# A change to a kernel

A Trainium2 kernel in raw Bass. Each change is traced through the code before it is run; then its result is given, and at the end why.

## The inputs

From the reference program:

~~~python
kernel_name = 'mk_prb_d1_jaxref_r4_b4ee80'
~~~

The reference program's inputs, by name, type and shape:

~~~text
L0_attn_x: float32 [2, 2048, 256]
L0_attn_Wq: float32 [256, 256]
L0_attn_Wk: float32 [256, 256]
L0_attn_Wv: float32 [256, 256]
L0_attn_Wo: float32 [256, 256]
L0_attn_bo: float32 [256]
L0_ffn_router_w: float32 [8, 256]
L0_ffn_expert_w1: float32 [8, 1024, 256]
L0_ffn_expert_w2: float32 [8, 256, 1024]
~~~

## The kernel

This version passes the check below. Parts that the changes do not touch are left out, as marked.

~~~python
from contextlib import ExitStack
import concourse.bass as bass
from concourse import mybir
ALU = mybir.AluOpType
ACT = mybir.ActivationFunctionType
F32 = mybir.dt.float32
F16 = mybir.dt.float16
I32 = mybir.dt.int32
AX = mybir.AxisListType.X
P = 128
B, SEQ, D = 2, 2048, 256
TOK = B * SEQ
NT = TOK // P
NW = SEQ // P
HEADS, LH, DH = 16, 4, 16
GD = (HEADS - LH) * DH
LD = LH * DH
KC = D // P
E, F, TOPK = 8, 1024, 2
FC = F // P
G = 2 * P
NG = (TOK * TOPK + E * (G - 1)) // G
NB = G // P * NG
PAD = P
BIG = 3.0e38
XS, WS, HS, AS = 256.0, 64.0, 16.0, 64.0
QS = 16.0
UN_XW, UN_AW, UN_HW = 1 / (XS * WS), 1 / (AS * WS), 1 / (HS * WS)
CQ, CK, CR, CV = 0, GD, 2 * GD, 2 * GD + E
NTOKC = CV + D
GA, GB = 128, 64
CTX = GA + 1 + GB + 1
VC = LD + CTX
DS = bass.ds
def block_kernel(nc, x, wq, wk, wv, wo, bo, rwt, w1c, w2c, out):
    with ExitStack() as ctx:
        def sb(name, shape, dt=F32):
            return ctx.enter_context(nc.sbuf_tensor(name, shape, dt))
        def sem(name):
            return ctx.enter_context(nc.semaphore(name))
        def pair(name, shape, dt=F32):
            return [sb(f"{name}{b}", shape, dt) for b in range(2)]
        xn_rows = nc.dram_tensor("xn_rows", (TOK + PAD, D), F32).ap()
        w1h, w1l = sb("w1h", [P, E * KC * F], F16), sb("w1l", [P, E * KC * F], F16)
        w2h, w2l = sb("w2h", [P, E * FC * D], F16), sb("w2l", [P, E * FC * D], F16)
        stage = pair("stage", [P, F])
        wtok = [sb(f"wtok{n}", [P, KC, NTOKC], F16) for n in "hl"]
        wqk = [sb(f"wqk{n}", [P, KC, 2, LH, 2, DH], F16) for n in "hl"]
        wout = [sb(f"wout{n}", [P, KC, D], F16) for n in "hl"]
        ident = sb("ident", [P, P])
# ... lines 51 to 55 left out
        xin, xn, xb = pair("xin", [P, D]), pair("xn", [P, D]), pair("xb", [P, D])
# ... lines 57 to 64 left out
        ss, pt = sb("ss", [P, LH, 2 * P]), sb("pt", [P, LH, 2, P])
        spare = pair("spare", [P, LH, 2 * P])
# ... lines 67 to 71 left out
        attn, res = pair("attn", [P, D]), pair("res", [P, D])
        rows_from, rows_to = pair("rows_from", [P, 2], I32), pair("rows_to", [P, 2], I32)
        ath, atl = pair("ath", [P, D], F16), pair("atl", [P, D], F16)
        bank = [ctx.enter_context(nc.psum_tensor(f"bank{n}", [P, 512], F32)) for n in range(8)]
        def view(t, off, *shape, dt=F32):
            n = 1
            for m in shape:
                n *= m
            flat = t[:].rearrange("p a b -> p (a b)") if len(t.shape) == 3 else (
                t[:].rearrange("p a b c -> p (a b c)") if len(t.shape) == 4 else t[:])
            if dt is F16:
                ap = flat[:, off:off + n // 2].bitcast(F16)
            else:
                ap = flat[:, off:off + n]
                if dt is not F32:
                    ap = ap.bitcast(dt)
            names = "abcd"[:len(shape)]
            if len(shape) == 1:
                return ap
            return ap.rearrange(f"p ({' '.join(names)}) -> p {' '.join(names)}",
                                **{c: m for c, m in zip(names[:-1], shape[:-1])})
        small = spare[1]
        c0 = 0
# ... lines 95 to 133 left out
        with nc.Block() as block:
            @block.sync
            def _(sp):
                for b in range(2):
                    sp.dma_start(xin[b][:], x[b * SEQ:b * SEQ + P, :]).then_inc(x_loaded[b], 16)
                for name, w in (("q", wq), ("k", wk), ("v", wv), ("o", wo)):
                    sp.dma_start(wsrc[name], w.rearrange("(k p) n -> p k n", p=P)).then_inc(got_w, 16)
                sp.dma_start(rsrc, rwt.rearrange("(k p) n -> p k n", p=P)).then_inc(got_w, 16)
                sp.dma_start(bias[:], bo.partition_broadcast(P)).then_inc(got_c, 16)
                for m, w in enumerate((w1c, w2c)):
                    sp.dma_start(stage[m][:], w[0:P, :]).then_inc(w_loaded[m], 16)
                sp.wait_ge(zeroed, 1)
                sp.dma_start(xn_rows[TOK:TOK + PAD, :], zero_rows).then_inc(padded, 16)
                sp.dma_start(out[TOK:TOK + PAD, :], zero_rows).then_inc(padded, 16)
                sp.wait_ge(got_c, 16)
                sp.wait_ge(padded, 32)
            @block.gpsimd
            def _(pool):
                pool.memset(ident[:], 0.0).then_inc(pool_const, 1)
                pool.memset(causal[:, 0:2 * P], 0.0).then_inc(pool_const, 1)
                pool.memset(causal[:, 2 * P:3 * P], BIG).then_inc(pool_const, 1)
                pool.memset(ctx_mask[:], 1.0).then_inc(pool_const, 1)
                pool.memset(minus_half[:], -0.5).then_inc(pool_const, 1)
                pool.memset(low_row[:], -QS * UN_XW).then_inc(pool_const, 1)
                pool.wait_ge(pool_const, 6)
                pool.affine_select(out=ident[:], in_=ident[:], compare_op=ALU.not_equal, fill=1.0, base=0,
                                   pattern=[[-1, P]], channel_multiplier=1).then_inc(pool_const, 1)
                pool.affine_select(out=causal[:, P:2 * P], in_=causal[:, P:2 * P], compare_op=ALU.is_ge,
                                   fill=BIG, base=0, pattern=[[-1, P]], channel_multiplier=1).then_inc(pool_const, 1)
                step = 8
                for c0, width in ((0, GA), (GA + 1, GB)):
                    v = ctx_mask[:, c0:c0 + width].rearrange("p (h e) -> p h e", e=DH)
                    for base, mult, sign in ((0, 1, -DH), (DH - 1, -1, DH)):
                        pool.wait_ge(pool_const, step)
                        pool.affine_select(out=v, in_=v, compare_op=ALU.is_ge, fill=0.0, base=base,
                                           pattern=[[sign, width // DH], [0, DH]],
                                           channel_multiplier=mult).then_inc(pool_const, 1)
                        step += 1
                for base, mult, sign in ((-DH, 1, -32), (31, -1, 32)):
                    pool.wait_ge(pool_const, step)
                    pool.affine_select(out=low_row[:, 0:LH], in_=low_row[:, 0:LH], compare_op=ALU.is_ge, fill=0.0,
                                       base=base, pattern=[[sign, LH]], channel_multiplier=mult).then_inc(pool_const, 1)
                    step += 1
                pool.memset(sm["one"], 1.0)
                for name, pattern, base, mult in (("order", [-1, E], E, 0), ("jiota", [1, NG], 0, 0),
                                                  ("pcol", [0, 1], 0, 1), ("tok", [P, NT], -TOK, 1)):
                    ins = pool.iota(sm[name], pattern=[pattern], base=base, channel_multiplier=mult,
                                    allow_small_or_imprecise_dtypes=True)
                ins.then_inc(pool_const, 1)
                pool.wait_ge(s["veps_in"], 1)
                pool.tensor_tensor(rstd[0][:], veps[0][:], minus_half[:], ALU.pow).then_inc(s["rstd_in"], 1)
            @block.scalar
            def _(act):
                act.wait_ge(got_w, 80)
                for dst, src in jobs:
                    act.activation(dst(0), src, ACT.Copy, scale=WS).then_inc(w_hi, 1)
            @block.vector
            def _(dve):
                for b in range(2):
                    dve.memset(kt[b][:], 0.0).then_inc(zeroed, 1)
                    dve.memset(val[b][1][:, 0:LD], 0.0)
                    dve.memset(cum[b][:], 0.0)
                    dve.memset(ke[b][:, GD:D], 0.0)
                    for odd in range(2):
                        dve.memset(val[b][odd][:, LD + GA:LD + GA + 1], 1.0)
                        dve.memset(val[b][odd][:, VC - 1:VC], 1.0)
                dve.wait_ge(x_loaded[0], 16)
                dve.bn_stats(stats[0][:], xin[0][:]).then_inc(s["stats_in"], 1)
                dve.wait_ge(s["stats_in"], 1)
                dve.bn_aggr(mv[0][:], stats[0][:]).then_inc(s["aggregated"], 1)
                dve.wait_ge(s["aggregated"], 1)
                dve.tensor_scalar(veps[0][:], mv[0][:, 1:2], 1e-5, None, ALU.add).then_inc(s["veps_in"], 1)
                dve.wait_ge(s["rstd_in"], 1)
                dve.tensor_scalar(xn[0][:], xin[0][:], mv[0][:, 0:1], rstd[0][:], ALU.subtract,
                                  ALU.mult).then_inc(s["xn_in"], 1)
                for c, (dst, src) in enumerate(jobs):
                    dve.wait_ge(w_hi, c + 1)
                    dve.scalar_tensor_tensor(out=dst(1), in0=src, scalar=WS, in1=dst(0),
                                             op0=ALU.mult, op1=ALU.subtract).then_inc(w_lo, 1)
                dve.wait_ge(pool_const, 14)
                dve.tensor_reduce(low_row[:, LH:LH + 1], low_row[:, 0:LH], AX, ALU.add)
                dve.wait_ge(w_lo, len(jobs))
                for b in range(2):
                    dve.memset(qs[b][:, GD:D], 0.0)
        def stepper(eng, name, first):
            value = eng.alloc_register(name)
            eng.reg_mov(value, first)
            def wait(semaphore, written_out=None):
                if written_out is not None:
                    eng.wait_ge(semaphore, written_out)
                else:
                    eng.wait_ge(semaphore, value)
                    eng.reg_add(value, value, 1)
            return wait
        class Step:
            def __init__(self, eng, i, b, u=None):
                self.eng, self.i, self.b, self.u = eng, i, b, i % 2 if u is None else u
            def has(self, off):
                return not isinstance(self.i, int) or 0 <= 2 * self.i + self.b + off < NT
            def last(self, n):
                return isinstance(self.i, int) and 2 * self.i + self.b == NT + n
            def row(self, off):
                return (self.b + off) % 2
# ... lines 237 to 244 left out
            def wait(self, semaphore, off):
                c = self.b + off + 1
                if isinstance(self.i, int):
                    if 2 * self.i + c > 0:
                        self.eng.wait_ge(semaphore, 2 * self.i + c)
                else:
                    self.eng.wait_ge(semaphore, 2 * self.i + c)
            def wait_dma(self, semaphores, off):
                k = self.window(off) + 1
                if not isinstance(k, int) or k > 0:
                    self.eng.wait_ge(semaphores[self.row(off)], 16 * k)
        HEAD = 4
        def tile_stepper(eng, name, off):
            wait = stepper(eng, name, HEAD + off + 1)
            return lambda semaphore, t: wait(semaphore, 2 * t.i + t.b + off + 1 if isinstance(t.i, int) else None)
        def steps(eng, emit):
            for t in range(HEAD):
                emit(Step(eng, t // 2, t % 2))
            with eng.Fori(HEAD // 4, (NT - 4) // 4) as n:
                for t in range(4):
                    emit(Step(eng, 2 * n + t // 2, t % 2, t // 2))
            for t in range(NT - 4, NT + 3):
                emit(Step(eng, t // 2, t % 2))
        def three(pe, dst, lhs, rhs, chunks):
            terms = [(k, a, c) for k in chunks for a, c in ((0, 0), (0, 1), (1, 0))]
            for n, (k, a, c) in enumerate(terms):
                ins = pe.matmul(dst, lhs(a, k), rhs(c, k), start=(n == 0), stop=(n == len(terms) - 1))
            return ins
        b_xnt, b_tok0, b_tok1, b_s, b_ctx, b_att, b_out = bank[0], bank[1], bank[2], bank[3:5], bank[5], bank[6], bank[7]
        TE = NT * E
# ... lines 275 to 277 left out
        both = view(spare[0], TE, NT, E, dt=F16)
# ... lines 279 to 281 left out
        nbk, nbi, incb, offb = view(xb[0], 0, E), view(xb[0], E, E, dt=I32), view(xb[0], 2 * E, E), view(xb[0], 3 * E, E)
        cmp = view(ss, 0, NG, E)
        CH, MB = 2, 4
# ... lines 285 to 287 left out
        slot_row = view(xn[0], 0, NB, dt=I32)
        slot_gate = view(xn[0], NB, NB)
        expert_of = view(xn[1], 0, NG, dt=I32)
# ... lines 291 to 309 left out
        def route_values(pool):
            val = sm["val"].rearrange("p t c v -> p (t c) v")
            pool.wait_ge(val_in, 1)
            with pool.Fori(0, NT * TOPK // CH // MB) as i:
                for m in range(MB):
# ... lines 315 to 317 left out
                    pool.tensor_tensor(blk_vals[m][:, 0, :, :], onehot_blk[m][:, 0:1, :].to_broadcast([P, 2, NB]),
                                       val[:, col, :].rearrange("p c v -> p (c v)").unsqueeze(2)
                                       .to_broadcast([P, 2, NB]), ALU.mult).then_inc(vals_in, 1)
        def route_act(act):
            act.wait_ge(gate_exp, 1)
# ... lines 323 to 334 left out
        def route_counts(pe):
# ... lines 336 to 339 left out
            pe.matmul(bank[0][:, 0:TE], tri, flat, start=True, stop=True)
            pe.matmul(bank[1][:, 0:TE], ones16, flat, start=True, stop=True).then_inc(counted, 1)
        def route_tables(pe):
            pe.wait_ge(zeros_in, 1)
# ... lines 344 to 355 left out
        done = [0]
        def then(dve, ins):
            done[0] += 1
            ins.then_inc(routed, 1)
            dve.wait_ge(routed, done[0])
        def per_token(ap):
            return ap.unsqueeze(2).to_broadcast([P, NT, E])
        def per_expert(ap):
            return ap.unsqueeze(1).to_broadcast([P, NT, E])
        def route_top2(dve):
# ... lines 366 to 375 left out
            pick(rest, sm["m2"], oh2)
            dve.tensor_tensor(both, oh1, oh2, ALU.add).then_inc(both_in, 1)
            dve.tensor_tensor(sm["dn"], sm["m2"], sm["m1"], ALU.subtract).then_inc(gate_exp, 1)
        def route_slots(dve):
# ... lines 380 to 393 left out
            then(dve, dve.tensor_tensor(rank, bank[0][:, 0:TE].rearrange("p (t e) -> p t e", e=E),
                                   excl.rearrange("p e t -> p t e"), ALU.add))
            then(dve, dve.tensor_scalar(nbi, incl[:, :, NT - 1], float(G - 1), None, ALU.add))
            then(dve, dve.tensor_scalar(nbi, nbi, 8, None, ALU.arith_shift_right))
            then(dve, dve.tensor_copy(nbk, nbi))
            then(dve, dve.tensor_tensor_scan(incb, sm["one"][:, 0:E], nbk, 0.0, ALU.mult, ALU.add))
            then(dve, dve.tensor_tensor(offb, incb, nbk, ALU.subtract))
# ... lines 401 to 434 left out
        with nc.Block() as block:
            @block.sync
            def _(sp):
                def load_x(t, off):
                    sp.dma_start(xin[t.row(off)][:], x[DS(t.first_row(off), P), :]).then_inc(x_loaded[t.row(off)], 16)
                def load_weights(t, off):
                    m, w = t.row(off), (w1c, w2c)[t.row(off)]
                    sp.dma_start(stage[m][:], w[DS(t.window(off) * P, P), :]).then_inc(w_loaded[m], 16)
                def store_xn(t, off):
                    b = t.row(off)
                    t.wait(s["xn_in"], off)
                    sp.dma_start(xn_rows[DS(t.first_row(off), P), :], xn[b][:]).then_inc(xn_stored[b], 16)
                def step(t):
                    if t.has(-3):
                        b = t.row(-3)
                        t.wait(s["res_in"], -3)
                        sp.dma_start(out[DS(t.first_row(-3), P), :], res[b][:]).then_inc(res_stored[b], 16)
                    if t.has(-2):
                        b = t.row(-2)
                        t.wait(s["res_in"], -4)
                        sp.dma_start(xb[b][:], x[DS(t.first_row(-2), P), :]).then_inc(xb_loaded[b], 16)
                    if t.has(1):
                        store_xn(t, 1)
                    if t.has(3):
                        load_x(t, 3)
                    if t.has(2):
                        t.wait(s["stage_lo"], 0)
                        load_weights(t, 2)
                first = Step(sp, 0, 0)
                store_xn(first, 0)
                load_x(first, 2)
                steps(sp, step)
                for b in range(2):
                    sp.wait_ge(xn_stored[b], 16 * NW)
                    sp.wait_ge(res_stored[b], 16 * NW)
            @block.gpsimd
            def _(pool):
                wait_hi = tile_stepper(pool, "hi_value", 0)
                def step(t):
                    if t.has(-1):
                        b = t.row(-1)
                        t.wait(s["kexp_in"], -1)
                        pool.tensor_tensor(ke[b][:, 0:GD], ke[b][:, 0:GD], krelu[b][:], ALU.add).then_inc(s["ke_in"], 1)
                    if t.has(1):
                        rstd_of(t, 1)
                    if t.has(-2):
                        b = t.row(-2)
                        t.wait(s["new_in"], -2)
                        t.wait(s["att_ps"], -2)
                        pool.tensor_tensor(cum[b][:], cum0[b][:], new1[b][:], ALU.add).then_inc(s["cum_in"], 1)
                        if t.last(1):
                            route_constants(pool)
                        t.wait_dma(xb_loaded, -2)
                        pool.tensor_tensor(xb[b][:], xb[b][:], bias[:], ALU.add).then_inc(s["xb_in"], 1)
                    if t.has(0):
                        m = t.row(0)
                        hi, lo = ((w1h, w1l), (w2h, w2l))[m]
                        wait_hi(s["stage_hi"], t)
                        pool.tensor_scalar(stage[m][:], stage[m][:], WS, 1.0, ALU.mult, ALU.mult).then_inc(s["stage_up"], 1)
                        t.wait(s["stage_up"], 0)
                        pool.tensor_tensor(lo[:, DS(t.window(0) * F, F)], stage[m][:], hi[:, DS(t.window(0) * F, F)],
                                           ALU.subtract).then_inc(s["stage_lo"], 1)
                def rstd_of(t, off):
                    b = t.row(off)
                    t.wait(s["veps_in"], off)
                    pool.tensor_tensor(rstd[b][:], veps[b][:], minus_half[:], ALU.pow).then_inc(s["rstd_in"], 1)
                steps(pool, step)
                route_values(pool)
# ... lines 503 to 669 left out
            def _(dve):
# ... lines 671 to 702 left out
                def step(t):
                    if t.has(-3):
# ... lines 705 to 708 left out
                        dve.scalar_tensor_tensor(out=res[b][:], in0=b_out[:, D:2 * D], scalar=UN_AW, in1=xb[b][:],
                                                 op0=ALU.mult, op1=ALU.add).then_inc(s["res_in"], 1)
                    if t.has(0):
                        b = t.row(0)
# ... lines 713 to 732 left out
                    if t.has(-1):
# ... lines 734 to 740 left out
                        t.wait(s["new0_in"], -1)
                        dve.tensor_tensor(cum0[b][:], cum[b][:], new0[b][:], ALU.add).then_inc(s["cum0_in"], 1)
                    if t.has(-2):
                        b = t.row(-2)
# ... lines 745 to 747 left out
                    if t.has(-1):
                        b = t.row(-1)
                        t.wait(s["cum0_in"], -1)
                        dve.tensor_scalar(den[b][:, :, 1], cum0[b][:, GA:CTX:GB + 1], 1e-6, None,
                                          ALU.add).then_inc(s["den_in"], 1)
                    if t.has(1):
                        normed(t, 1)
# ... lines 755 to 792 left out
                    if t.has(0):
                        b = t.row(0)
                        t.wait(s["qexp_in"], 0)
                        dve.tensor_reduce(qsum[b][:], heads(qs[b][:, 0:GD]), AX, ALU.add).then_inc(s["qsum_in"], 1)
                        t.wait(s["qsum_in"], 0)
                        dve.reciprocal(qrec[b][:], qsum[b][:]).then_inc(s["qrec_in"], 1)
# ... lines 799 to 806 left out
                        route_slots(dve)
                steps(dve, step_or_route)
                route_onehots(dve)
        H = G // P
        FQ = FC // 4
        bX, bH, bY = bank[0], bank[1:5], bank[5:7]
        xg = [[xin[0], xin[1]], [xb[0], xb[1]]]
        yg = [[res[0], res[1]], [attn[0], attn[1]]]
        xh = [view(stage[0], m * D, KC, G, dt=F16) for m in range(2)]
        xl = [view(stage[0], (2 + m) * D, KC, G, dt=F16) for m in range(2)]
        hid = [view(buf, q * FQ * G, FQ * G) for buf in (ss, small) for q in range(2)]
        hh, hl = view(pt, 0, FC, G, dt=F16), view(spare[0], 0, FC, G, dt=F16)
        names = ("xgt xgh_in xgl_in h0 h1 h2 h3 hid0 hid1 hid2 hid3 hh0 hh1 hh2 hh3 hl0 hl1 hl2 hl3 "
                 "y_ps0 y_ps1 y_in0 y_in1 from_in to_in").split()
        e = {n: sem("e_" + n) for n in names}
        gathered = [sem(f"gathered{m}") for m in range(2)]
        scattered = [sem(f"scattered{m}") for m in range(2)]
        def groups(run, emit, first=0):
            for j in range(first):
                emit(j // 2, j % 2)
            with run.Fori(first // 2, (NG - 3) // 2) as i:
                for m in range(2):
                    emit(i, m)
            for j in range(NG - 3, NG):
                emit(j // 2, j % 2)
        def upto(i, m, ahead=0):
            return 2 * i + (m + ahead + 3)
        def slot(i, m, ahead):
            return (m + ahead) % 2, i + (m + ahead) // 2
        def beyond(i, m, ahead):
            return isinstance(i, int) and 2 * i + m + ahead >= NG
        def quarter(ap, q):
            return ap[:, q * FQ:(q + 1) * FQ, :].rearrange("p f n -> p (f n)")
        with nc.Block() as block:
            @block.gpsimd
            def _(pool):
                wait_rows = stepper(pool, "rows_value", 1)
                wait_y = [stepper(pool, f"y{h}_value", 3) for h in range(H)]
                def gather(i, m, ahead):
                    if beyond(i, m, ahead):
                        return
                    n, _k = slot(i, m, ahead)
                    pool.wait_ge(e["from_in"], upto(i, m, ahead))
                    wait_rows(e["xgt"])
                    for h in range(H):
                        pool.indirect_dma_start(out=xg[n][h][:], out_offset=None, in_=xn_rows,
                                                in_offset=bass.IndirectOffsetOnAxis(ap=rows_from[n][:, h:h + 1], axis=0))\
                            .then_inc(gathered[n], 16)
                def step(i, m):
                    gather(i, m, 3)
                    n, k = slot(i, m, -1)
                    pool.wait_ge(e["to_in"], upto(i, m))
                    for h in range(H):
                        if h:
                            pool.wait_ge(scattered[m], 16 * (H * i + h))
                        elif not (isinstance(k, int) and k < 0):
                            pool.wait_ge(scattered[n], 16 * (H * k + H))
                        wait_y[h](e[f"y_in{h}"])
                        pool.indirect_dma_start(out=out, in_=yg[m][h][:], in_offset=None, compute_op=ALU.add,
                                                out_offset=bass.IndirectOffsetOnAxis(ap=rows_to[m][:, h:h + 1], axis=0))\
                            .then_inc(scattered[m], 16)
                for n in range(3):
                    gather(0, n, 0)
                groups(pool, step, first=2)
                for m in range(2):
                    pool.wait_ge(scattered[m], 16 * H * ((NG + 1 - m) // 2))
            @block.tensor
            def _(pe):
                for n in ("xgt", "h0", "h1", "h2", "h3", "y_ps0", "y_ps1"):
                    pe.sem_inc(e[n], 2)
                def turn_rows(i, m, ahead):
                    if beyond(i, m, ahead):
                        return
                    n, k = slot(i, m, ahead)
                    pe.wait_ge(gathered[n], 16 * (H * k + H))
                    pe.wait_ge(e["xgl_in"], upto(i, m, ahead - 1))
                    for h in range(H):
                        for c in range(KC):
                            c0 = c * G + h * P
                            ins = pe.transpose(bX[:, c0:c0 + P], xg[n][h][:, c * P:(c + 1) * P], ident[:])
                    ins.then_inc(e["xgt"], 1)
                def first(i, m, ahead, between=lambda: None):
                    if beyond(i, m, ahead):
                        return
                    n, k = slot(i, m, ahead)
                    which = pe.value_load(expert_of[0:1, DS(2 * i + m + ahead, 1)], min_val=0, max_val=E - 1)
                    pe.wait_ge(e["xgl_in"], upto(i, m, ahead))
                    xt = (xh[n], xl[n])
                    for f in range(FC):
                        if f == FC // 2:
                            between()
                        if f % FQ == 0:
                            pe.wait_ge(e[f"hid{f // FQ}"], upto(i, m, ahead - 1))
                        ins = three(pe, bH[f // FQ][:, f % FQ * G:(f % FQ + 1) * G],
                                    lambda a, c: (w1h, w1l)[a][:, DS(which * (KC * F) + (c * F + f * P), P)],
                                    lambda a, c: xt[a][:, c, :], range(KC))
                        if f % FQ == FQ - 1:
                            ins.then_inc(e[f"h{f // FQ}"], 1)
                def step(i, m):
                    first(i, m, 1)
                    turn_rows(i, m, 2)
                    which = pe.value_load(expert_of[0:1, DS(2 * i + m, 1)], min_val=0, max_val=E - 1)
                    for h in range(H):
                        pe.wait_ge(e[f"y_in{h}"], upto(i, m, -1))
                        for f in range(FC):
                            if h == 0 and f % FQ == 0:
                                pe.wait_ge(e[f"hl{f // FQ}"], upto(i, m))
                            for a, c in ((0, 0), (0, 1), (1, 0)):
                                ins = pe.matmul(bY[h][:, 0:D], (hh, hl)[a][:, f, h * P:(h + 1) * P],
                                                (w2h, w2l)[c][:, DS(which * (FC * D) + f * D, D)],
                                                start=(f == a == c == 0), stop=(f == FC - 1 and a == 1))
                        ins.then_inc(e[f"y_ps{h}"], 1)
                turn_rows(0, 0, 0)
                first(0, 0, 0, between=lambda: turn_rows(0, 1, 0))
                groups(pe, step)
            @block.scalar
            def _(act):
                for n in ("xgh_in", "hid0", "hid1", "hid2", "hid3", "hh0", "hh1", "hh2", "hh3"):
                    act.sem_inc(e[n], 2)
                def rows_hi(i, m, ahead):
                    if beyond(i, m, ahead):
                        return
                    n, _k = slot(i, m, ahead)
                    act.wait_ge(e["xgt"], upto(i, m, ahead))
                    act.wait_ge(e["h3"], upto(i, m, ahead - 2))
                    act.activation(xh[n].rearrange("p k n -> p (k n)"), bX[:], ACT.Copy,
                                   scale=XS).then_inc(e["xgh_in"], 1)
                def gelu(i, m, ahead, between=lambda: None):
                    if beyond(i, m, ahead):
                        return
                    for q in range(4):
                        if q == 2:
                            between()
                        act.wait_ge(e[f"h{q}"], upto(i, m, ahead))
                        act.wait_ge(e[f"hl{q}"], upto(i, m, ahead - 1))
                        act.activation(hid[q], bH[q][:], ACT.Gelu, scale=UN_XW).then_inc(e[f"hid{q}"], 1)
                def step(i, m):
                    act.wait_ge(e["y_ps1"], upto(i, m, -1))
                    for q in range(4):
                        act.wait_ge(e[f"hid{q}"], upto(i, m))
                        act.activation(quarter(hh, q), hid[q], ACT.Copy, scale=HS).then_inc(e[f"hh{q}"], 1)
                    gelu(i, m, 1)
                    rows_hi(i, m, 2)
                rows_hi(0, 0, 0)
                gelu(0, 0, 0, between=lambda: rows_hi(0, 1, 0))
                groups(act, step)
            @block.vector
            def _(dve):
                for n in ("xgl_in", "hl0", "hl1", "hl2", "hl3", "y_in0", "y_in1", "from_in", "to_in"):
                    dve.sem_inc(e[n], 2)
                def rows_of(i, m, ahead):
                    if beyond(i, m, ahead):
                        return
                    n, k = slot(i, m, ahead)
                    if not (isinstance(k, int) and k == 0):
                        dve.wait_ge(gathered[n], 16 * H * k)
                    dve.tensor_copy(rows_from[n][:], slot_row[:, DS(4 * i + H * (m + ahead), H)]).then_inc(e["from_in"], 1)
                def rows_lo(i, m, ahead):
                    if beyond(i, m, ahead):
                        return
                    n, _k = slot(i, m, ahead)
                    dve.wait_ge(e["xgh_in"], upto(i, m, ahead))
                    dve.scalar_tensor_tensor(out=xl[n].rearrange("p k n -> p (k n)"), in0=bX[:], scalar=XS,
                                             in1=xh[n].rearrange("p k n -> p (k n)"),
                                             op0=ALU.mult, op1=ALU.subtract).then_inc(e["xgl_in"], 1)
                def step(i, m):
                    for q in range(4):
                        dve.wait_ge(e[f"hh{q}"], upto(i, m))
                        dve.scalar_tensor_tensor(out=quarter(hl, q), in0=hid[q], scalar=HS, in1=quarter(hh, q),
                                                 op0=ALU.mult, op1=ALU.subtract).then_inc(e[f"hl{q}"], 1)
                    rows_of(i, m, 3)
                    if not (isinstance(i, int) and i == 0):
                        dve.wait_ge(scattered[m], 16 * H * i)
                    dve.tensor_copy(rows_to[m][:], slot_row[:, DS(4 * i + H * m, H)]).then_inc(e["to_in"], 1)
                    rows_lo(i, m, 2)
                    for h in range(H):
                        dve.wait_ge(e[f"y_ps{h}"], upto(i, m))
                        dve.tensor_scalar(yg[m][h][:], bY[h][:, 0:D], slot_gate[:, DS(4 * i + (H * m + h), 1)], UN_HW,
                                          ALU.mult, ALU.mult).then_inc(e[f"y_in{h}"], 1)
                for n in range(3):
                    rows_of(0, n, 0)
                rows_lo(0, 0, 0)
                rows_lo(0, 1, 0)
                groups(dve, step, first=2)
def kernel(**inputs):
    import numpy as _np
    import concourse.bacc as _bacc
    from concourse import mybir as _mybir
    from concourse.bass_utils import run_bass_kernel_spmd as _run
    a = {n: _np.asarray(v) for n, v in inputs.items()}
    w1 = a["L0_ffn_expert_w1"].transpose(0, 2, 1)
    w2 = a["L0_ffn_expert_w2"].transpose(0, 2, 1)
    w2 = w2.reshape(E, 2, FC // 2, P, D).transpose(0, 1, 3, 2, 4)
    arrays = {
        "x": a["L0_attn_x"].reshape(TOK, D),
        "wq": a["L0_attn_Wq"], "wk": a["L0_attn_Wk"], "wv": a["L0_attn_Wv"], "wo": a["L0_attn_Wo"],
        "bo": a["L0_attn_bo"],
        "rwt": a["L0_ffn_router_w"].T,
        "w1c": w1.reshape(E * KC * P, F),
        "w2c": w2.reshape(E * 2 * P, FC // 2 * D),
    }
    arrays = {n: _np.ascontiguousarray(v) for n, v in arrays.items()}
    nc = _bacc.Bacc("TRN2", target_bir_lowering=False, num_devices=1)
    args = [nc.dram_tensor(n, v.shape, _mybir.dt.from_np(v.dtype), kind="ExternalInput").ap()
            for n, v in arrays.items()]
    out = nc.dram_tensor("out", (TOK + PAD, D), F32, kind="ExternalOutput").ap()
    block_kernel(nc, *args, out)
    got = _run(nc, [arrays], core_ids=[0]).results[0]["out"]
    return got[:TOK].reshape(B, SEQ, D)
~~~

## The check

Each version is built for the chip and then run in the instruction-level simulator with its race detector on. The run must end, and the outputs must be finite and agree with the reference within bounds. A version can fail by a data race, a semaphore race, a deadlock, NaN or inf, wrong values, a read of memory that it has not written, or a refusal by the build. The simulator fills memory that was never written with NaN and refuses most reads of bytes that still belong to an earlier tile. The race detector takes semaphore waits and drains, with what follows from them, as order. Queue order serves between TensorE's matmuls and transposes, except in the row-tile case below; on another engine it does not order a compute instruction's write after an earlier compute instruction's read, whatever the distance. It also counts as data races, when nothing orders them, two engines on one PSUM bank and 32-partition quadrant, reads included; two matmuls from different row tiles of one tiling mode into one bank and quadrant; and two Pool instructions in which different Q7 cores both read or both write the same 16 partitions, the cores being counted from each operand's start partition. A wait on an engine's compute instruction covers its earlier compute instructions. Most reads of SBUF or PSUM bytes last written under another tensor's name are refused, padding included.

## Change 1, to the kernel above

~~~diff
--- before.py
+++ after.py
@@ -18,9 +18,9 @@
 KC = D // P
 E, F, TOPK = 8, 1024, 2
 FC = F // P
-G = 2 * P
+G = P
 NG = (TOK * TOPK + E * (G - 1)) // G
-NB = G // P * NG
+NB = NG
 PAD = P
 BIG = 3.0e38
 XS, WS, HS, AS = 256.0, 64.0, 16.0, 64.0
@@ -215,7 +215,7 @@
                 dve.wait_ge(w_lo, len(jobs))
                 for b in range(2):
                     dve.memset(qs[b][:, GD:D], 0.0)
-        def stepper(eng, name, first):
+        def stepper(eng, name, first, by=1):
             value = eng.alloc_register(name)
             eng.reg_mov(value, first)
             def wait(semaphore, written_out=None):
@@ -223,7 +223,7 @@
                     eng.wait_ge(semaphore, written_out)
                 else:
                     eng.wait_ge(semaphore, value)
-                    eng.reg_add(value, value, 1)
+                    eng.reg_add(value, value, by)
             return wait
         class Step:
             def __init__(self, eng, i, b, u=None):
@@ -394,7 +394,7 @@
             then(dve, dve.tensor_tensor(rank, bank[0][:, 0:TE].rearrange("p (t e) -> p t e", e=E),
                                    excl.rearrange("p e t -> p t e"), ALU.add))
             then(dve, dve.tensor_scalar(nbi, incl[:, :, NT - 1], float(G - 1), None, ALU.add))
-            then(dve, dve.tensor_scalar(nbi, nbi, 8, None, ALU.arith_shift_right))
+            then(dve, dve.tensor_scalar(nbi, nbi, 7, None, ALU.arith_shift_right))
             then(dve, dve.tensor_copy(nbk, nbi))
             then(dve, dve.tensor_tensor_scan(incb, sm["one"][:, 0:E], nbk, 0.0, ALU.mult, ALU.add))
             then(dve, dve.tensor_tensor(offb, incb, nbk, ALU.subtract))
@@ -807,187 +807,195 @@
                         route_slots(dve)
                 steps(dve, step_or_route)
                 route_onehots(dve)
-        H = G // P
-        FQ = FC // 4
-        bX, bH, bY = bank[0], bank[1:5], bank[5:7]
-        xg = [[xin[0], xin[1]], [xb[0], xb[1]]]
-        yg = [[res[0], res[1]], [attn[0], attn[1]]]
-        xh = [view(stage[0], m * D, KC, G, dt=F16) for m in range(2)]
-        xl = [view(stage[0], (2 + m) * D, KC, G, dt=F16) for m in range(2)]
-        hid = [view(buf, q * FQ * G, FQ * G) for buf in (ss, small) for q in range(2)]
-        hh, hl = view(pt, 0, FC, G, dt=F16), view(spare[0], 0, FC, G, dt=F16)
-        names = ("xgt xgh_in xgl_in h0 h1 h2 h3 hid0 hid1 hid2 hid3 hh0 hh1 hh2 hh3 hl0 hl1 hl2 hl3 "
-                 "y_ps0 y_ps1 y_in0 y_in1 from_in to_in").split()
+        FH = FC // 2
+        bX, bH, bY = (bank[0], bank[7]), (bank[1:3], bank[3:5]), bank[5:7]
+        xg, yg = [xin[0], xin[1], xb[0], xb[1]], [res[0], res[1], attn[0], attn[1]]
+        row_from = [rows_from[n // 2][:, n % 2:n % 2 + 1] for n in range(4)]
+        row_to = [rows_to[n // 2][:, n % 2:n % 2 + 1] for n in range(4)]
+        xh = [view(stage[0], m * P, KC, G, dt=F16) for m in range(2)]
+        xl = [view(stage[0], (2 + m) * P, KC, G, dt=F16) for m in range(2)]
+        hid = [[view(buf, q * FH * G, FH * G) for q in range(2)] for buf in (ss, small)]
+        hh = [view(pt, m * (FC * G // 2), FC, G, dt=F16) for m in range(2)]
+        hl = [view(spare[0], m * (FC * G // 2), FC, G, dt=F16) for m in range(2)]
+        names = "xgt xgh_in xgl_in h0 h1 hid0 hid1 hh0 hh1 hl0 hl1 y_ps y_in from_in to_in".split()
         e = {n: sem("e_" + n) for n in names}
-        gathered = [sem(f"gathered{m}") for m in range(2)]
-        scattered = [sem(f"scattered{m}") for m in range(2)]
-        def groups(run, emit, first=0):
-            for j in range(first):
-                emit(j // 2, j % 2)
-            with run.Fori(first // 2, (NG - 3) // 2) as i:
-                for m in range(2):
-                    emit(i, m)
-            for j in range(NG - 3, NG):
-                emit(j // 2, j % 2)
-        def upto(i, m, ahead=0):
-            return 2 * i + (m + ahead + 3)
-        def slot(i, m, ahead):
-            return (m + ahead) % 2, i + (m + ahead) // 2
-        def beyond(i, m, ahead):
-            return isinstance(i, int) and 2 * i + m + ahead >= NG
-        def quarter(ap, q):
-            return ap[:, q * FQ:(q + 1) * FQ, :].rearrange("p f n -> p (f n)")
+        gathered = [sem(f"gathered{n}") for n in range(4)]
+        scattered = [sem(f"scattered{n}") for n in range(2)]
+        LEAD = 4
+        class Block:
+            def __init__(self, i, m):
+                self.i, self.m = i, m
+            def at(self, off):
+                return 4 * self.i + (self.m + off)
+            def has(self, off):
+                return not isinstance(self.i, int) or 0 <= self.at(off) < NG
+            def two(self, off):
+                return (self.m + off) % 2
+            def four(self, off):
+                return (self.m + off) % 4
+            def done(self, off):
+                return self.at(off) + (LEAD + 1)
+            def dma_done(self, off):
+                return 16 * (self.i + (self.m + off) // 4 + 1)
+            def dma_done_of_two(self, off):
+                return 16 * (2 * self.i + (self.m + off) // 2 + 1)
+        def blocks(run, emit):
+            for j in range(4):
+                emit(Block(0, j))
+            with run.Fori(1, (NG - 3) // 4) as i:
+                for m in range(4):
+                    emit(Block(i, m))
+            for j in range((NG - 3) // 4 * 4, NG):
+                emit(Block(j // 4, j % 4))
+        def half(ap, q):
+            return ap[:, q * FH:(q + 1) * FH, :].rearrange("p f n -> p (f n)")
         with nc.Block() as block:
             @block.gpsimd
             def _(pool):
-                wait_rows = stepper(pool, "rows_value", 1)
-                wait_y = [stepper(pool, f"y{h}_value", 3) for h in range(H)]
-                def gather(i, m, ahead):
-                    if beyond(i, m, ahead):
+                wait_rows, wait_y = stepper(pool, "rows_value", 1), stepper(pool, "y_value", LEAD + 1)
+                def gather(k, off):
+                    if not k.has(off):
                         return
-                    n, _k = slot(i, m, ahead)
-                    pool.wait_ge(e["from_in"], upto(i, m, ahead))
+                    n = k.four(off)
+                    pool.wait_ge(e["from_in"], k.done(off))
                     wait_rows(e["xgt"])
-                    for h in range(H):
-                        pool.indirect_dma_start(out=xg[n][h][:], out_offset=None, in_=xn_rows,
-                                                in_offset=bass.IndirectOffsetOnAxis(ap=rows_from[n][:, h:h + 1], axis=0))\
-                            .then_inc(gathered[n], 16)
-                def step(i, m):
-                    gather(i, m, 3)
-                    n, k = slot(i, m, -1)
-                    pool.wait_ge(e["to_in"], upto(i, m))
-                    for h in range(H):
-                        if h:
-                            pool.wait_ge(scattered[m], 16 * (H * i + h))
-                        elif not (isinstance(k, int) and k < 0):
-                            pool.wait_ge(scattered[n], 16 * (H * k + H))
-                        wait_y[h](e[f"y_in{h}"])
-                        pool.indirect_dma_start(out=out, in_=yg[m][h][:], in_offset=None, compute_op=ALU.add,
-                                                out_offset=bass.IndirectOffsetOnAxis(ap=rows_to[m][:, h:h + 1], axis=0))\
-                            .then_inc(scattered[m], 16)
+                    pool.indirect_dma_start(out=xg[n][:], out_offset=None, in_=xn_rows,
+                                            in_offset=bass.IndirectOffsetOnAxis(ap=row_from[n], axis=0))\
+                        .then_inc(gathered[n], 16)
+                def step(k):
+                    gather(k, 3)
+                    n = k.four(0)
+                    pool.wait_ge(e["to_in"], k.done(0))
+                    if k.has(-1):
+                        pool.wait_ge(scattered[k.two(-1)], k.dma_done_of_two(-1))
+                    wait_y(e["y_in"])
+                    pool.indirect_dma_start(out=out, in_=yg[n][:], in_offset=None, compute_op=ALU.add,
+                                            out_offset=bass.IndirectOffsetOnAxis(ap=row_to[n], axis=0))\
+                        .then_inc(scattered[k.two(0)], 16)
                 for n in range(3):
-                    gather(0, n, 0)
-                groups(pool, step, first=2)
-                for m in range(2):
-                    pool.wait_ge(scattered[m], 16 * H * ((NG + 1 - m) // 2))
+                    gather(Block(0, 0), n)
+                blocks(pool, step)
+                for n in range(2):
+                    pool.wait_ge(scattered[n], 16 * ((NG + 1 - n) // 2))
             @block.tensor
             def _(pe):
-                for n in ("xgt", "h0", "h1", "h2", "h3", "y_ps0", "y_ps1"):
-                    pe.sem_inc(e[n], 2)
-                def turn_rows(i, m, ahead):
-                    if beyond(i, m, ahead):
+                for n in ("xgt", "h0", "h1", "y_ps"):
+                    pe.sem_inc(e[n], LEAD)
+                def turn_rows(k, off):
+                    if not k.has(off):
                         return
-                    n, k = slot(i, m, ahead)
-                    pe.wait_ge(gathered[n], 16 * (H * k + H))
-                    pe.wait_ge(e["xgl_in"], upto(i, m, ahead - 1))
-                    for h in range(H):
-                        for c in range(KC):
-                            c0 = c * G + h * P
-                            ins = pe.transpose(bX[:, c0:c0 + P], xg[n][h][:, c * P:(c + 1) * P], ident[:])
+                    n, m = k.four(off), k.two(off)
+                    pe.wait_ge(gathered[n], k.dma_done(off))
+                    pe.wait_ge(e["xgl_in"], k.done(off - 2))
+                    for c in range(KC):
+                        c0 = c * P
+                        ins = pe.transpose(bX[m][:, c0:c0 + P], xg[n][:, c * P:(c + 1) * P], ident[:])
                     ins.then_inc(e["xgt"], 1)
-                def first(i, m, ahead, between=lambda: None):
-                    if beyond(i, m, ahead):
+                def first(k, off):
+                    if not k.has(off):
                         return
-                    n, k = slot(i, m, ahead)
-                    which = pe.value_load(expert_of[0:1, DS(2 * i + m + ahead, 1)], min_val=0, max_val=E - 1)
-                    pe.wait_ge(e["xgl_in"], upto(i, m, ahead))
-                    xt = (xh[n], xl[n])
+                    m = k.two(off)
+                    which = pe.value_load(expert_of[0:1, DS(k.at(off), 1)], min_val=0, max_val=E - 1)
+                    pe.wait_ge(e["xgl_in"], k.done(off))
+                    xt = (xh[m], xl[m])
                     for f in range(FC):
-                        if f == FC // 2:
-                            between()
-                        if f % FQ == 0:
-                            pe.wait_ge(e[f"hid{f // FQ}"], upto(i, m, ahead - 1))
-                        ins = three(pe, bH[f // FQ][:, f % FQ * G:(f % FQ + 1) * G],
+                        q = f // FH
+                        if f % FH == 0:
+                            pe.wait_ge(e[f"hid{q}"], k.done(off - 2))
+                        ins = three(pe, bH[m][q][:, f % FH * G:(f % FH + 1) * G],
                                     lambda a, c: (w1h, w1l)[a][:, DS(which * (KC * F) + (c * F + f * P), P)],
                                     lambda a, c: xt[a][:, c, :], range(KC))
-                        if f % FQ == FQ - 1:
-                            ins.then_inc(e[f"h{f // FQ}"], 1)
-                def step(i, m):
-                    first(i, m, 1)
-                    turn_rows(i, m, 2)
-                    which = pe.value_load(expert_of[0:1, DS(2 * i + m, 1)], min_val=0, max_val=E - 1)
-                    for h in range(H):
-                        pe.wait_ge(e[f"y_in{h}"], upto(i, m, -1))
-                        for f in range(FC):
-                            if h == 0 and f % FQ == 0:
-                                pe.wait_ge(e[f"hl{f // FQ}"], upto(i, m))
-                            for a, c in ((0, 0), (0, 1), (1, 0)):
-                                ins = pe.matmul(bY[h][:, 0:D], (hh, hl)[a][:, f, h * P:(h + 1) * P],
-                                                (w2h, w2l)[c][:, DS(which * (FC * D) + f * D, D)],
-                                                start=(f == a == c == 0), stop=(f == FC - 1 and a == 1))
-                        ins.then_inc(e[f"y_ps{h}"], 1)
-                turn_rows(0, 0, 0)
-                first(0, 0, 0, between=lambda: turn_rows(0, 1, 0))
-                groups(pe, step)
+                        if f % FH == FH - 1:
+                            ins.then_inc(e[f"h{q}"], 1)
+                def second(k):
+                    m = k.two(0)
+                    which = pe.value_load(expert_of[0:1, DS(k.at(0), 1)], min_val=0, max_val=E - 1)
+                    pe.wait_ge(e["y_in"], k.done(-2))
+                    for f in range(FC):
+                        if f % FH == 0:
+                            pe.wait_ge(e[f"hl{f // FH}"], k.done(0))
+                        for a, c in ((0, 0), (0, 1), (1, 0)):
+                            ins = pe.matmul(bY[m][:, 0:D], (hh, hl)[a][m][:, f, :],
+                                            (w2h, w2l)[c][:, DS(which * (FC * D) + f * D, D)],
+                                            start=(f == a == c == 0), stop=(f == FC - 1 and a == 1))
+                    ins.then_inc(e["y_ps"], 1)
+                def step(k):
+                    first(k, 1)
+                    turn_rows(k, 2)
+                    second(k)
+                turn_rows(Block(0, 0), 0)
+                turn_rows(Block(0, 0), 1)
+                first(Block(0, 0), 0)
+                blocks(pe, step)
             @block.scalar
             def _(act):
-                for n in ("xgh_in", "hid0", "hid1", "hid2", "hid3", "hh0", "hh1", "hh2", "hh3"):
-                    act.sem_inc(e[n], 2)
-                def rows_hi(i, m, ahead):
-                    if beyond(i, m, ahead):
+                for n in ("xgh_in", "hid0", "hid1", "hh0", "hh1"):
+                    act.sem_inc(e[n], LEAD)
+                def rows_hi(k, off):
+                    if not k.has(off):
                         return
-                    n, _k = slot(i, m, ahead)
-                    act.wait_ge(e["xgt"], upto(i, m, ahead))
-                    act.wait_ge(e["h3"], upto(i, m, ahead - 2))
-                    act.activation(xh[n].rearrange("p k n -> p (k n)"), bX[:], ACT.Copy,
+                    m = k.two(off)
+                    act.wait_ge(e["xgt"], k.done(off))
+                    act.wait_ge(e["h1"], k.done(off - 2))
+                    act.activation(xh[m].rearrange("p k n -> p (k n)"), bX[m][:, 0:D], ACT.Copy,
                                    scale=XS).then_inc(e["xgh_in"], 1)
-                def gelu(i, m, ahead, between=lambda: None):
-                    if beyond(i, m, ahead):
+                def gelu(k, off):
+                    if not k.has(off):
                         return
-                    for q in range(4):
-                        if q == 2:
-                            between()
-                        act.wait_ge(e[f"h{q}"], upto(i, m, ahead))
-                        act.wait_ge(e[f"hl{q}"], upto(i, m, ahead - 1))
-                        act.activation(hid[q], bH[q][:], ACT.Gelu, scale=UN_XW).then_inc(e[f"hid{q}"], 1)
-                def step(i, m):
-                    act.wait_ge(e["y_ps1"], upto(i, m, -1))
-                    for q in range(4):
-                        act.wait_ge(e[f"hid{q}"], upto(i, m))
-                        act.activation(quarter(hh, q), hid[q], ACT.Copy, scale=HS).then_inc(e[f"hh{q}"], 1)
-                    gelu(i, m, 1)
-                    rows_hi(i, m, 2)
-                rows_hi(0, 0, 0)
-                gelu(0, 0, 0, between=lambda: rows_hi(0, 1, 0))
-                groups(act, step)
+                    m = k.two(off)
+                    for q in range(2):
+                        act.wait_ge(e[f"h{q}"], k.done(off))
+                        act.wait_ge(e[f"hl{q}"], k.done(off - 2))
+                        act.activation(hid[m][q], bH[m][q][:], ACT.Gelu, scale=UN_XW).then_inc(e[f"hid{q}"], 1)
+                def step(k):
+                    m = k.two(0)
+                    act.wait_ge(e["y_ps"], k.done(-2))
+                    for q in range(2):
+                        act.wait_ge(e[f"hid{q}"], k.done(0))
+                        act.activation(half(hh[m], q), hid[m][q], ACT.Copy, scale=HS).then_inc(e[f"hh{q}"], 1)
+                    gelu(k, 1)
+                    rows_hi(k, 2)
+                rows_hi(Block(0, 0), 0)
+                rows_hi(Block(0, 0), 1)
+                gelu(Block(0, 0), 0)
+                blocks(act, step)
             @block.vector
             def _(dve):
-                for n in ("xgl_in", "hl0", "hl1", "hl2", "hl3", "y_in0", "y_in1", "from_in", "to_in"):
-                    dve.sem_inc(e[n], 2)
-                def rows_of(i, m, ahead):
-                    if beyond(i, m, ahead):
+                for n in ("xgl_in", "hl0", "hl1", "y_in", "from_in", "to_in"):
+                    dve.sem_inc(e[n], LEAD)
+                wait_scattered = [stepper(dve, f"scattered{n}_value", 16, 16) for n in range(2)]
+                def rows_of(k, off):
+                    if not k.has(off):
                         return
-                    n, k = slot(i, m, ahead)
-                    if not (isinstance(k, int) and k == 0):
-                        dve.wait_ge(gathered[n], 16 * H * k)
-                    dve.tensor_copy(rows_from[n][:], slot_row[:, DS(4 * i + H * (m + ahead), H)]).then_inc(e["from_in"], 1)
-                def rows_lo(i, m, ahead):
-                    if beyond(i, m, ahead):
+                    n = k.four(off)
+                    dve.tensor_copy(row_from[n], slot_row[:, DS(k.at(off), 1)]).then_inc(e["from_in"], 1)
+                def rows_lo(k, off):
+                    if not k.has(off):
                         return
-                    n, _k = slot(i, m, ahead)
-                    dve.wait_ge(e["xgh_in"], upto(i, m, ahead))
-                    dve.scalar_tensor_tensor(out=xl[n].rearrange("p k n -> p (k n)"), in0=bX[:], scalar=XS,
-                                             in1=xh[n].rearrange("p k n -> p (k n)"),
+                    m = k.two(off)
+                    dve.wait_ge(e["xgh_in"], k.done(off))
+                    dve.scalar_tensor_tensor(out=xl[m].rearrange("p k n -> p (k n)"), in0=bX[m][:, 0:D],
+                                             scalar=XS, in1=xh[m].rearrange("p k n -> p (k n)"),
                                              op0=ALU.mult, op1=ALU.subtract).then_inc(e["xgl_in"], 1)
-                def step(i, m):
-                    for q in range(4):
-                        dve.wait_ge(e[f"hh{q}"], upto(i, m))
-                        dve.scalar_tensor_tensor(out=quarter(hl, q), in0=hid[q], scalar=HS, in1=quarter(hh, q),
+                def step(k):
+                    m, n = k.two(0), k.four(0)
+                    for q in range(2):
+                        dve.wait_ge(e[f"hh{q}"], k.done(0))
+                        dve.scalar_tensor_tensor(out=half(hl[m], q), in0=hid[m][q], scalar=HS, in1=half(hh[m], q),
                                                  op0=ALU.mult, op1=ALU.subtract).then_inc(e[f"hl{q}"], 1)
-                    rows_of(i, m, 3)
-                    if not (isinstance(i, int) and i == 0):
-                        dve.wait_ge(scattered[m], 16 * H * i)
-                    dve.tensor_copy(rows_to[m][:], slot_row[:, DS(4 * i + H * m, H)]).then_inc(e["to_in"], 1)
-                    rows_lo(i, m, 2)
-                    for h in range(H):
-                        dve.wait_ge(e[f"y_ps{h}"], upto(i, m))
-                        dve.tensor_scalar(yg[m][h][:], bY[h][:, 0:D], slot_gate[:, DS(4 * i + (H * m + h), 1)], UN_HW,
-                                          ALU.mult, ALU.mult).then_inc(e[f"y_in{h}"], 1)
+                    rows_of(k, 3)
+                    rows_lo(k, 2)
+                    if k.has(-4):
+                        wait_scattered[k.two(-4)](scattered[k.two(-4)])
+                    dve.tensor_copy(row_to[n], slot_row[:, DS(k.at(0), 1)]).then_inc(e["to_in"], 1)
+                    dve.wait_ge(e["y_ps"], k.done(0))
+                    dve.tensor_scalar(yg[n][:], bY[m][:, 0:D], slot_gate[:, DS(k.at(0), 1)], UN_HW,
+                                      ALU.mult, ALU.mult).then_inc(e["y_in"], 1)
                 for n in range(3):
-                    rows_of(0, n, 0)
-                rows_lo(0, 0, 0)
-                rows_lo(0, 1, 0)
-                groups(dve, step, first=2)
+                    rows_of(Block(0, 0), n)
+                rows_lo(Block(0, 0), 0)
+                rows_lo(Block(0, 0), 1)
+                blocks(dve, step)
 def kernel(**inputs):
     import numpy as _np
     import concourse.bacc as _bacc
~~~

### Trace

1. Hunks in order.
   - Constants: `G` goes 256 to 128, `NB` becomes `NG`. These reach `cmp`, `slot_row`, `slot_gate`, `expert_of`, `sm["jiota"]` and the block one-hots.
   - `stepper` gains `by=1`.
   - `nbi` is shifted by 7 instead of 8.
   - Last stage: two 128-row blocks alternate. `bX` is banks 0 and 7, `bH` banks (1,2) and (3,4), `bY` banks 5 and 6. There are four `xg`/`yg` buffers, four index columns, `xh`/`xl` in `stage[0]`, `hid` in `ss`/`small`, `hh` in `pt`, `hl` in `spare[0]`.
   - Semaphores: 15 in `e`, four `gathered`, two `scattered`. `blocks` replaces `groups`; the `gathered` wait in `rows_of` is removed.

2. Counts. `TOK*TOPK` = 8192. Before, `NG` = 10232//256 = 39 and `NB` = 78. After, `NG` = 9208//128 = 71 and `NB` = 71. The sum over experts of (c+127)>>7 is at most (8192+1016)/128 = 71.9, hence 71 as an integer. `float(G - 1)` with shift 7 gives exactly that ceiling.

3. Views. `cmp` takes 71*8 = 568 of `ss`'s 1024 floats. `slot_row` is 0..70 and `slot_gate` 71..141 of `xn[0]`'s 256. `expert_of` is 71 of 256. `jiota` grows by 32 floats in `small`, whose packing is left out. Does an odd `NB` break a half-width view? The visible broadcasts use `NB` with a factor of 2, so those totals stay even. The one-hot blocks shrink. Parts of `route_slots`, `route_onehots` and `route_tables` are left out; no fault can be read from them.

4. Last-stage space. `xh`/`xl` are 256 F16 = 128 floats each, at 0,128,256,384 of `stage[0]`. Each `hid` is 512 floats, two per 1024-float buffer. `hh`/`hl` are 1024 F16 = 512 floats at offsets 0 and 512. None overlap. `bH[m][q]` holds 4*128 = 512 fp32, one bank. Each transpose and matmul output stays in one bank.

5. Loop coverage. Written-out blocks are 0..3. `Fori(1, (71-3)//4)` is i = 1..16, blocks 4..67. The tail is range(68, 71): 68, 69, 70. Inside the loop `has` is always true; the furthest lookahead is 67+3 = 70, in range. In the tail `has(3)` is false at 68, `has(2)` at 69 and `has(1)` at 70. Every block is gathered, turned, computed and scattered once.

6. Compute counts. Each `e` starts at `LEAD` = 4, and block b raises it to b+5, which is `done` for b. Block 0: PE waits `xgl_in` ≥ 3 (`done(-2)`), met by 4. Block 6: `hid` wait is `done(4)` = 9, reached by gelu of block 4. Block 70: second waits `hl` ≥ 75, the last increment. The four PE, five ACT and six DVE initial increments cover all 15 names.

7. Gather side. `wait_rows` begins at 1, so gather b waits `xgt` ≥ b+1. Buffer b%4 was last read by transposes of b-4, which bring `xgt` to b+1. Gather 4 waits 5, the count after block 0's transposes. `gathered[n]` target is 16*(b//4+1): block 6 gives 32, block 70 gives 16*18 = 288. Gather b+4 is issued only after PE passed the wait for b, so two DMAs never fill one count together.

8. The removed wait: can `rows_of` overwrite an index column while a gather reads it? At DVE step j it writes column (j+3)%4, last used by gather j-1. Before that DVE waits `hh{q}` ≥ `done(0)`. ACT made that after `hid` of j, made after `h{q}` of j. PE issued first(j) after `turn_rows` of j-1, which waited `gathered` for j-1. At step 1 the column of gather 0 is thus free; at step 67, that of gather 66. The chain closes it, and the neighbouring column is other bytes.

9. Scatter side. Pool waits `scattered[two(-1)]` ≥ 16*(2i+(m-1)//2+1). Block 4: 16*(2-1+1) = 32 on semaphore 1, exactly blocks 1 and 3. Block 5: 16*3 = 48 on semaphore 0, blocks 0, 2, 4. Accumulating DMAs therefore never overlap; the Trainium skill's "DMA: Bandwidth & Descriptors" page requires waiting for the earlier accumulate on the same bytes. The final waits are 16*36 for evens and 16*35 for odds, matching 71 blocks.

10. DVE's reuse of `row_to`/`yg`. `wait_scattered` per parity starts at 16 and adds 16. Block 4 waits 16 on semaphore 0 (scatter 0), block 5 16 on semaphore 1 (scatter 1), block 6 32 (scatter 2), block 70 16*34 (scatter 66, the 34th even one). Can a later scatter help meet a count early? Scatter j-2 is issued only after j-3, which waited for j-4, so no. Pool then waits `to_in` and `y_in` ≥ j+5 through a register beginning at 5.

11. PSUM banks. `turn_rows(b)` writes `bX[b%2]` after `xgl_in` reaches b-2's count, and DVE's `rows_lo` came after ACT's `rows_hi`. The next ACT read of that bank waits `xgt` of b, behind that. `first(b)` writes `bH[m][q]` after `hid{q}` of b-2. The gelu reads it after `h{q}` of b. `second(b)` waits `y_in` of b-2, and DVE reads after `y_ps`. Two engines never meet on a bank.

12. SBUF reuse. `xh[m]` is rewritten after `h1` of b-2, which followed `xgl_in` of b-2, covering both PE and DVE readers. `xl[m]` inherits that through `xgh_in`. `hid[m][q]` is rewritten after `hl{q}` of b-2; DVE had waited `hh{q}`, so ACT's own earlier read is also complete. `hh[m]` waits `y_ps` of b-2. `hl[m]` follows DVE's own wait on `y_ps` at step b-2.

13. Deadlock? PE step j, first(j+1), needs `rows_lo(j+1)` in DVE step j-1. That needs `rows_hi(j+1)` in ACT step j-1, after gelu(j). Those need first(j) and `turn_rows(j+1)` of PE step j-1. The latter needs gather(j+1) in Pool step j-2, fed by `rows_of` in DVE step j-2. Scatter j-3, before it on Pool, needs `y_in` of j-3 from DVE step j-3, which needs `y_ps` from PE step j-3. Every edge goes to an earlier step or an earlier place. The prologue runs turn 0, turn 1, first 0 on PE against hi 0, hi 1, gelu 0 on ACT and lo 0, lo 1 on DVE, with no cycle.

14. Operands. Index columns are `[P,1]` int32 as before, the DMAs stay on Pool, matmul operands are F16 and PSUM writes fp32. `value_load` reads entries 0..70 of `expert_of`. The semaphore count falls from 29 to 21 in this stage. Negative constants in register expressions also occur in `Step.wait`.

15. Forecast: no printed line yields a fault. The riskiest new access is `rows_of` without its DMA wait, closed by `dve.wait_ge(e[f"hh{q}"], k.done(0))` through PE's `gathered` wait. The remaining doubt is the left-out routing code under the new `G` and odd `NB`. A pass is the likely result.

Verdict before the run: it passes the check (chance of passing: 83 in 100).

### Result

The version passed the check. It also gave the right result on a Trainium2 chip.

## Why change 1 passed

A near version failed with a data race:

~~~text
PsumBankConflict: PSUM bank conflict (core 0): PE WRITE(bank0) and the earlier Activation READ(bank0) both use PSUM bank 0, partitions 0-31, and nothing orders them: the earlier instruction is Activation instruction #655 and engine PE is only synchronized with Activation instructions through #654.
Prior Instruction I-6946 : ACT Activation wait:S[e_h1]>=3 out=[dt.float16@stage0_set:[[2048, 128], [1, 256]]] in=[dt.float32@bank0_set:[[512, 128], [1, 256]], 0, 256, 0] func=ActivationFunctionType.Copy  update:S[e_xgh_in]++1
[cut]
~~~

From that version to this one:

~~~diff
--- before.py
+++ after.py
@@ -809,5 +809,5 @@
                 route_onehots(dve)
         FH = FC // 2
-        bX, bH, bY = bank[0], (bank[1:3], bank[3:5]), bank[5:7]
+        bX, bH, bY = (bank[0], bank[7]), (bank[1:3], bank[3:5]), bank[5:7]
         xg, yg = [xin[0], xin[1], xb[0], xb[1]], [res[0], res[1], attn[0], attn[1]]
         row_from = [rows_from[n // 2][:, n % 2:n % 2 + 1] for n in range(4)]
@@ -889,6 +889,6 @@
                     pe.wait_ge(e["xgl_in"], k.done(off - 2))
                     for c in range(KC):
-                        c0 = m * D + c * P
-                        ins = pe.transpose(bX[:, c0:c0 + P], xg[n][:, c * P:(c + 1) * P], ident[:])
+                        c0 = c * P
+                        ins = pe.transpose(bX[m][:, c0:c0 + P], xg[n][:, c * P:(c + 1) * P], ident[:])
                     ins.then_inc(e["xgt"], 1)
                 def first(k, off):
@@ -938,5 +938,5 @@
                     act.wait_ge(e["xgt"], k.done(off))
                     act.wait_ge(e["h1"], k.done(off - 2))
-                    act.activation(xh[m].rearrange("p k n -> p (k n)"), bX[:, m * D:(m + 1) * D], ACT.Copy,
+                    act.activation(xh[m].rearrange("p k n -> p (k n)"), bX[m][:, 0:D], ACT.Copy,
                                    scale=XS).then_inc(e["xgh_in"], 1)
                 def gelu(k, off):
@@ -975,5 +975,5 @@
                     m = k.two(off)
                     dve.wait_ge(e["xgh_in"], k.done(off))
-                    dve.scalar_tensor_tensor(out=xl[m].rearrange("p k n -> p (k n)"), in0=bX[:, m * D:(m + 1) * D],
+                    dve.scalar_tensor_tensor(out=xl[m].rearrange("p k n -> p (k n)"), in0=bX[m][:, 0:D],
                                              scalar=XS, in1=xh[m].rearrange("p k n -> p (k n)"),
                                              op0=ALU.mult, op1=ALU.subtract).then_inc(e["xgl_in"], 1)
~~~

The likeliest place to break was the transpose stage, because `turn_rows` runs two blocks deep: beyond its own gather, block b waits only for `e["xgl_in"]` at `k.done(off - 2)`, block b-2's count. Nothing in that wait covers block b-1. Inside `step`, `first(k, 1)` has already waited for b-1's `xgl_in` before `turn_rows(k, 2)`, but in the prologue `turn_rows` of block 1 directly follows that of block 0, so ACT and DVE may still be reading block 0's product. The line `bX, bH, bY = (bank[0], bank[7]), (bank[1:3], bank[3:5]), bank[5:7]` keeps this right: b and b-1 lie in different banks, and the wait covers the last user of b's own bank.

The near version kept both parities in halves of `bank[0]`. Its message shows ACT reading 256 columns from offset 0 with `S[e_h1]>=3`. `done(off - 2)` is 3 for block 0, so this is `rows_hi` of block 0. The PE instruction is cut; likely it is a transpose of `turn_rows(Block(0, 0), 1)`, whose `xgl_in` wait is 4, already met by `LEAD`. The columns are disjoint, but the deciding rule, from the check's text and the message, is that two engines on one bank and 32-partition quadrant need an order. The Trainium skill's "PSUM — Partial Sum Buffer" page says the same of hardware. The other pairs are ordered: `hid` at b-2 for `bH`, `y_in` at b-2 for `bY`.

The trace in hindsight. The forecast was right. Step 11 decided it: `xgl_in` of b-2 guards `bX[b%2]`. It left implicit that block b-1 uses the other bank, which is what the near version lacked, and step 15 ranked the index columns as the greater risk. Step 10 is false in "`to_in` and `y_in` ≥ j+5 through a register beginning at 5": only `y_in` uses that register (`wait_y`, `LEAD + 1` = 5), while `to_in` is waited by `k.done(0)`, the same value j+5. The other counts hold on recount: 71 blocks, tail 68 to 70, 16*34 at block 70, 29 to 21 semaphores. Steps 3 and 15 left open the unprinted routing code with odd `NB`; the simulator pass settles it for that check, and the separate chip run gave the right result.

To carry over. When a pipeline stage is deepened so that its producer waits only for the block two back, check, in the prologue too, that neighbouring blocks use different PSUM banks or that another wait orders them, since unordered accesses to disjoint columns of one bank still conflict between engines.
